# A change to a kernel

A Trainium2 kernel in raw Bass. Each change is traced through the code before it is run; then its result is given, and at the end why.

## The inputs

From the reference program:

~~~python
kernel_name = 'mk_early_fusion_d1_tok_img1024_r4_daef81'
~~~

The reference program's inputs, by name, type and shape:

~~~text
x: float32 [8, 1, 256, 256]
txt: float32 [8, 77, 256]
L0_attn_log_neg_real: float32 [64]
L0_attn_imag: float32 [64]
L0_attn_B_mat: float32 [64, 256]
L0_attn_C_mat: float32 [256, 64]
L0_attn_D: float32 [256]
L0_attn_gamma: float32 [256]
L0_attn_beta: float32 [256]
L0_ffn_gate_w: float32 [8, 256]
L0_ffn_gate_b: float32 [8]
L0_ffn_w1: float32 [8, 256, 1024]
L0_ffn_b1: float32 [8, 1024]
L0_ffn_w2: float32 [8, 1024, 256]
L0_ffn_b2: float32 [8, 256]
~~~

## The kernel

This version passes the check below. Parts that the changes do not touch are left out, as marked.

~~~python
from contextlib import ExitStack
import concourse.bass as bass
from concourse import mybir
F32, F16, BF16 = mybir.dt.float32, mybir.dt.float16, mybir.dt.bfloat16
I32, U32 = mybir.dt.int32, mybir.dt.uint32
ALU, ACT, AX = mybir.AluOpType, mybir.ActivationFunctionType, mybir.AxisListType
P = 128
BATCH, IMG, TXT, D = 8, 256, 77, 256
L = IMG + TXT
NTOK = BATCH * L
NTXT = BATCH * TXT
IMG_TILES = BATCH * IMG // P
TXT_TILES = -(-NTXT // P)
TXT_LAST = NTXT - (TXT_TILES - 1) * P
NT = IMG_TILES + TXT_TILES
STATE = 64
E, HID, TOPK = 8, 1024, 2
KD, KH = D // P, HID // P
SLOT_TILES = (TOPK * NTOK + E * (P - 1)) // P
ROWS = NTOK + P
MID = NTOK // 2
XW = D + E
EPS = 1e-5
TWO_PI = 6.283185307179586
PI_A = 6.28125
PI_B = 0.0019350051879882812
PI_C = TWO_PI - PI_A - PI_B
ROUND = 12582912.0
X_SCALE = 2.0 ** 9
TINY = 2.0 ** -60
BST_RING = 8
UNROLL = 20
PEEL = 2
LOOPS = (SLOT_TILES - PEEL - 4) // UNROLL
REST = range(PEEL + LOOPS * UNROLL, SLOT_TILES)
X_RING = 5
PACK = 8
def build(nc, t, out):
    with ExitStack() as ctx:
        def sb(name, shape, dt=F32):
            return ctx.enter_context(nc.sbuf_tensor(name, shape, dt))
        def sem(name):
            return ctx.enter_context(nc.semaphore(name))
# ... lines 44 to 53 left out
        ARENA = 18216
# ... lines 55 to 74 left out
        def w_buf(e):
            return e % 2 if e < E - 1 else 0
        def w_turn(e):
            return e // 2 + 1 if e < E - 1 else E // 2 + 1
        def w1_stage(e):
            return w1_buf[w_buf(e)]
        def w2_stage(e):
            return w2_buf[w_buf(e)]
# ... lines 83 to 113 left out
        pick = [take(NT, E) for _ in range(2)]
        slot_f, tile_f = take(TOPK, NT), take(TOPK, NT)
        picked = take(E, NT, dt=BF16, bytes_each=2)
        assert cursor[0] <= tables_end
        cursor[0] = 0
        onehot_slot = take(2 * NT, P, dt=F16, bytes_each=2)
        onehot_tile = take(2 * NT, SLOT_TILES, dt=F16, bytes_each=2)
        cursor[0] = 0
        h_act = [take(HID) for _ in range(2)]
# ... lines 123 to 131 left out
        iota_slot = sb("iota_slot", [P, P], F16)
        iota_tile = sb("iota_tile", [P, SLOT_TILES])
        token_val = sb("token_val", [P, NT])
        valid = sb("valid", [P, NT])
        prefix_w = sb("prefix_w", [P, P], BF16)
# ... lines 137 to 146 left out
        tr = [sb(f"tr{i}", [P, NT]) for i in range(3)]
        within_f = sb("within_f", [P, TOPK, NT], F16)
        ssm = sb("ssm", [P, 40])
        wmax = sb("wmax", [P, E, 3])
# ... lines 151 to 156 left out
        bank = [ctx.enter_context(nc.psum_tensor(f"bank{i}", [P, 512], F32)) for i in range(8)]
# ... lines 158 to 162 left out
        xn_dram = nc.dram_tensor("xn_rows", [ROWS, XW], F32, kind="Internal").ap()
# ... lines 164 to 168 left out
        v_step = sem("v_step")
# ... lines 170 to 187 left out
        y_psum, y_read = sem("y_psum"), sem("y_read")
        beta_done, txt_beta = sem("beta_done"), sem("txt_beta")
        angle_done, factors_done = sem("angle_done"), sem("factors_done")
        decay_done = sem("decay_done")
# ... lines 192 to 203 left out
        picked_done, rank_psum = sem("picked_done"), sem("rank_psum")
        onehots_done, onehot_pool, slot_psum = sem("onehots_done"), sem("onehot_pool"), sem("slot_psum")
        slots_done = sem("slots_done")
        b2_in = sem("b2_in")
        held = sem("held")
        x_idx, y_idx = sem("x_idx"), sem("y_idx")
        tile_onehot = sem("tile_onehot")
        x_here = [sem(f"x_here{i}") for i in range(X_RING)]
        x_turned = sem("x_turned")
# ... lines 213 to 218 left out
        TXTG = "text"
        PARTS = {"t0": (0, 2), "t1": (2, 4), "t2": (4, 5)}
        BACKS = {b + 1: [b] for b in range(BATCH)}
        for part, (k0, k1) in PARTS.items():
            BACKS[-(-min(k1 * P, NTXT) // TXT)].append(part)
        BACK = [g for step in sorted(BACKS) for g in BACKS[step]]
        FRONT = [TXTG] + list(range(BATCH))
        def group(g):
            if g == TXTG:
                return TXT_TILES, IMG_TILES, h_txt, u_txt
            if g in PARTS:
                k0, k1 = PARTS[g]
                return k1 - k0, IMG_TILES + k0, h_txt[:, k0:k1, :], u_txt[:, k0:k1, :]
            return 2, 2 * g, h[g % 3], u[g % 3]
        def f_no(g):
            return 1 if g in PARTS else FRONT.index(g) + 1
        def b_no(g):
            return BACK.index(g) + 1
        def segments(g):
            k0, k1 = PARTS[g]
            for k in range(k0, k1):
                for b in range(BATCH):
                    lo, hi_ = max(k * P, b * TXT), min((k + 1) * P, (b + 1) * TXT)
                    if lo < hi_:
                        yield k, lo - k * P, hi_ - k * P, b * L + IMG + lo - b * TXT
        N_SEG = sum(len(list(segments(g))) for g in PARTS)
        def wait_rows_out(eng):
            for i in range(3):
                eng.wait_ge(h1_out[i], 16 * len(range(i, BATCH, 3)))
                eng.wait_ge(xn_out[i], 16 * len(range(i, BATCH, 3)))
            eng.wait_ge(rest_out, 16 * (2 + 2 * N_SEG))
        def over_slots(x):
            return x.rearrange("p (a j) -> p a j", a=1).broadcast_to([P, NT, SLOT_TILES])
        def per_token(x):
            return x.rearrange("p (t a) -> p t a", a=1).broadcast_to([P, NT, SLOT_TILES])
        block = ctx.enter_context(nc.Block())
        @block.sync
        def _(sp):
            sp.dma_start(small[:, 0:16], t["cols"]).then_inc(cols_in, 16)
            def load_x(b):
                if b >= 1:
                    sp.wait_ge(diffs_done, b)
                sp.dma_start(x_top, t["x"][b, 0:IMG, :].rearrange("(k p) w -> p k w", p=P)).then_inc(x_in, 16)
                sp.dma_start(x_below, t["x"][b, 1:IMG + 1, :].rearrange("(k p) w -> p k w", p=P)).then_inc(x_in, 16)
            def frees(e):
                return e - 1 if e < E - 1 else e
            def load_w1(e):
                if e >= 2:
                    sp.wait_ge(lo1_done, frees(e))
                sp.dma_start(w1_stage(e), t["w1"][e].rearrange("(k p) h -> p k h", p=P)).then_inc(w1_in[w_buf(e)], 16)
            def load_w2(e):
                if e >= 2:
                    sp.wait_ge(lo2_done, frees(e))
                sp.dma_start(w2_stage(e), t["w2"][e].rearrange("(k p) o -> p k o", p=P)).then_inc(w2_in[w_buf(e)], 16)
# ... lines 273 to 284 left out
            sp.dma_start(xn_dram[NTOK:ROWS, :], zeros).then_inc(rest_out, 16)
            for name, dst in (("gateb_row", gateb_row), ("iota_slot", iota_slot[:, :]), ("iota_tile", iota_tile[:, :]),
                              ("token_val", token_val[:, :]), ("valid", valid[:, :]), ("prefix_w", prefix_w[:, :]),
                              ("ones_w", ones_w[:, :]), ("desc", desc[:, :]), ("pad_row", pad_row[:, :]),
                              ("ones_f", ones_f[:, :])):
                sp.dma_start(dst, t[name]).then_inc(consts2_in, 16)
            def store(g, dst, src, txt_src, ready, signal):
                sp.wait_ge(ready, b_no(g))
                if g in PARTS:
                    for k, p0, p1, row in segments(g):
                        sp.dma_start(dst[row:row + p1 - p0, 0:D], txt_src[p0:p1, k, :]).then_inc(rest_out, 16)
                else:
                    sp.dma_start(dst[L * g:L * g + IMG, 0:D].rearrange("(k p) d -> p k d", p=P),
                                 src(g)).then_inc(signal[g % len(signal)], 16)
            for step in range(BATCH + 2):
                if step + 2 < BATCH:
                    load_x(step + 2)
                for g in BACKS.get(step - 1, []):
                    store(g, xn_dram, lambda b: u[b % 3], u_txt, xn_done, xn_out)
                nxt = step + 2 if step + 2 < E - 1 else E - 1 if step == E - 2 else None
                if nxt is not None:
                    load_w1(nxt)
                    load_w2(nxt)
                for g in BACKS.get(step, []):
                    store(g, out, lambda b: h[b % 3], h_txt, h1_done, h1_out)
            sp.wait_ge(gates_done, 1)
# ... lines 311 to 317 left out
        def _(pool):
            G = nc.gpsimd
            n = [0]
            def link(ins):
                n[0] += 1
                ins.then_inc(p_step, 1)
                pool.wait_ge(p_step, n[0])
            def per_column(x, k):
                return x.rearrange("p (a d) -> p a d", a=1).broadcast_to([P, k, D])
            G.memset(h_txt[96:P, TXT_TILES - 1, :], 0.0).then_inc(txt_zeroed, 1)
            pool.wait_ge(txt_zeroed, 1)
            G.memset(zeros, 0.0).then_inc(zeroed, 1)
            pool.wait_ge(zeroed, 1)
            link(G.memset(turned_txt[:, NTXT:], 0.0))
            link(G.memset(mhalf[:, :], -0.5))
            def rstd_of(g, which, no):
                k, t0, _, _ = group(g)
                pool.wait_ge(stats_done[which], no)
                link(G.tensor_scalar(vpe[:, which, t0:t0 + k], mv[:, which, t0:t0 + k, 1], EPS, None, ALU.add))
                ins = G.tensor_tensor(rstd[:, which, t0:t0 + k], vpe[:, which, t0:t0 + k], mhalf[:, 0:k], ALU.pow)
                if which == 1 or g == TXTG:
                    ins.then_inc(rstd_done[which], 1)
                    return
                link(ins)
                link(G.tensor_scalar(vpe[:, which, t0:t0 + k], mv[:, which, t0:t0 + k, 0], -1.0, None, ALU.mult))
                G.tensor_tensor(shift[:, which // 2, t0:t0 + k], vpe[:, which, t0:t0 + k], rstd[:, which, t0:t0 + k],
                                ALU.mult).then_inc(rstd_done[which], 1)
            def diffs(b):
                pool.wait_ge(x_in, 32 * (b + 1))
                if b >= 1:
                    pool.wait_ge(sum_done, b)
                G.tensor_tensor(corner[:, 0, :, :], x_top[:, :, 0:D], x_below[:, :, 1:D + 1], ALU.subtract)
                G.tensor_tensor(corner[:, 1, :, :], x_below[:, :, 0:D], x_top[:, :, 1:D + 1],
                                ALU.subtract).then_inc(diffs_done, 1)
            def sums(b):
                pool.wait_ge(abs_done, b + 1)
                if b >= 3:
                    pool.wait_ge(h1_out[b % 3], 16 * (b // 3))
                    pool.wait_ge(xn_done, b_no(b - 3))
                G.tensor_tensor(h[b % 3], corner[:, 0, :, :], corner[:, 1, :, :], ALU.add).then_inc(sum_done, 1)
            def add_beta(g):
                k, _, hg, _ = group(g)
                pool.wait_ge(u_done, f_no(g))
                G.tensor_tensor(hg, hg, per_column(beta_row, k), ALU.add
                                ).then_inc(txt_beta if g == TXTG else beta_done, 1)
            def turn(b):
                pool.wait_ge(state_done, b + 1)
                if b >= 1:
                    pool.wait_ge(y_psum, b_no(b - 1))
                link(G.tensor_tensor(turned, state[:, 0:IMG], out_table[:, 0:IMG], ALU.mult))
                G.tensor_tensor(turned_txt[:, TXT * b:TXT * (b + 1)], state[:, IMG:L], out_table[:, IMG:L],
                                ALU.mult).then_inc(turned_done, 1)
            def factors():
                def col(i):
                    return ssm[:, i:i + 1]
                def op(dst, x, y, alu):
                    link(G.tensor_tensor(dst, x, y, alu))
                q, r, cos_1, sin_1 = col(0), col(1), col(5), col(4)
                theta, top, bottom = small[:, 1:2], small[:, 2:3], small[:, 3:4]
                re, im, den, cr, ci, tmp = (col(i) for i in (10, 11, 12, 13, 14, 15))
                pool.wait_ge(angle_done, 1)
                op(re, cos_1, r, ALU.mult)
                link(G.tensor_scalar(re, re, -1.0, None, ALU.add))
                op(im, sin_1, r, ALU.mult)
                op(den, q, q, ALU.mult)
                op(tmp, theta, theta, ALU.mult)
                op(den, den, tmp, ALU.add)
                op(den, den, mhalf[:, 0:1], ALU.pow)
                op(den, den, den, ALU.mult)
                op(cr, im, theta, ALU.mult)
                op(tmp, re, q, ALU.mult)
                op(cr, cr, tmp, ALU.subtract)
                op(cr, cr, den, ALU.mult)
                op(ci, im, q, ALU.mult)
                op(tmp, re, theta, ALU.mult)
                op(ci, ci, tmp, ALU.add)
                op(ci, ci, den, ALU.mult)
                link(G.tensor_scalar(ci, ci, -1.0, None, ALU.mult))
                op(col(16), ci, bottom, ALU.mult)
                op(tmp, cr, top, ALU.mult)
                op(col(16), col(16), tmp, ALU.add)
                op(col(17), ci, top, ALU.mult)
                op(tmp, cr, bottom, ALU.mult)
                G.tensor_tensor(col(17), col(17), tmp, ALU.subtract).then_inc(factors_done, 1)
            def largest(e):
                pool.wait_ge(squares_done, 2 * (e + 1))
                if e == 0:
                    pool.wait_ge(b1_max, 1)
                G.partition_all_reduce(wmax_all[:, e, :], wmax[:, e, :], P,
                                       bass.bass_isa.ReduceOp.max).then_inc(max_all, 1)
            diffs(0)
            sums(0)
            rstd_of(TXTG, 0, 1)
            diffs(1)
            rstd_of(0, 0, 2)
            factors()
            link(G.memset(decay, 1.0))
            G.tensor_scalar(decay, decay, ssm[:, 1:2], None, ALU.mult).then_inc(decay_done, 1)
            pool.wait_ge(consts_in, 16 * N_CONST)
            flat_diag = diag.rearrange("p k c -> p (k c)")
            link(G.tensor_scalar(flat_diag, flat_diag, 1.0, None, ALU.add))
            G.tensor_tensor(diag, diag, ident[:, :].rearrange("p (a c) -> p a c", a=1).broadcast_to([P, KD, P]),
                            ALU.mult).then_inc(diag_done, 1)
            sums(1)
            add_beta(TXTG)
            largest(0)
            for step in range(BATCH + 1):
                front, backs = step < BATCH, BACKS.get(step, [])
                if front:
                    add_beta(step)
                for g in backs:
                    rstd_of(g, 1, b_no(g))
                if 0 < step and step + 1 < BATCH:
                    sums(step + 1)
                if front:
                    turn(step)
                for g in backs:
                    rstd_of(g, 2, b_no(g))
                if step + 1 < BATCH:
                    rstd_of(step + 1, 0, f_no(step + 1))
                if step + 1 < E - 1:
                    largest(step + 1)
                if step == E - 1:
                    largest(E - 1)
                if step + 2 < BATCH:
                    diffs(step + 2)
            pool.wait_ge(consts2_in, 16 * N_CONST2)
            pool.wait_ge(tile_onehot, 1)
            k2 = slice(NT, 2 * NT)
            G.tensor_tensor(onehot_tile[:, k2, :], onehot_tile[:, k2, :], per_token(token_val[:, :]),
                            ALU.mult).then_inc(onehot_pool, 1)
            def hold():
                pool.sem_inc(held, 1)
            def gather_x(j, r):
                G.tensor_copy(token_index[:, r:r + 1], slot_token[:, bass.ds(j, 1)]).then_inc(x_idx, 1)
                pool.wait_ge(x_idx, j + 1)
                hold()
                G.indirect_dma_start(x_slot[r], None, xn_dram,
                                     bass.IndirectOffsetOnAxis(ap=token_index[:, r:r + 1], axis=0)
                                     ).then_inc(x_here[r], 16)
            def scatter(j, s, first=False):
                column = token_index[:, X_RING + s:X_RING + s + 1]
                G.tensor_copy(column, slot_token[:, bass.ds(j, 1)]).then_inc(y_idx, 1)
                pool.wait_ge(y_idx, j + 1)
                hold()
                pool.wait_ge(y_done, j + 1)
                hold()
                if not first:
                    pool.wait_ge(y_out, j * 16)
                    hold()
                G.indirect_dma_start(out, bass.IndirectOffsetOnAxis(ap=column, axis=0),
                                     y_gated[s], None, compute_op=ALU.add).then_inc(y_out, 16)
            def pool_step(j, s, r, first=False, x=True):
                if x:
                    gather_x(j + X_RING - 1, (r + X_RING - 1) % X_RING)
                scatter(j, s, first)
            pool.wait_ge(slots_done, 1)
            wait_rows_out(pool)
            pool.wait_ge(gates_out, 16 * (BATCH + N_SEG))
            for j in range(X_RING - 1):
                gather_x(j, j)
            for j in range(PEEL):
                pool_step(j, j, j, first=j == 0)
            with pool.Fori(0, LOOPS) as i:
                for k in range(UNROLL):
                    pool_step(i * UNROLL + (PEEL + k), k % 2, (PEEL + k) % X_RING)
            for j in REST:
                pool_step(j, j % 2, j % X_RING, x=j + X_RING - 1 < SLOT_TILES)
            pool.wait_ge(y_out, 16 * SLOT_TILES)
        @block.scalar
        def _(act):
            A = nc.scalar
            n = [0]
            def link(ins):
                n[0] += 1
                ins.then_inc(a_step, 1)
                act.wait_ge(a_step, n[0])
# ... lines 495 to 502 left out
            def absolute(b):
                act.wait_ge(diffs_done, b + 1)
                A.activation(corner, corner, ACT.Abs).then_inc(abs_done, 1)
            def copy_ut_txt():
                for i in range(KD * 2):
                    kd, part = i // 2, i % 2
                    lo, hi_ = (0, 4) if part == 0 else (4, 5)
                    act.wait_ge(ut_txt, i + 1)
                    A.activation(u_t_txt[:, kd, lo:hi_, :], ps_ut[:, 0:(hi_ - lo) * P].rearrange(
                        "p (a c) -> p a c", c=P), ACT.Copy).then_inc(ut_txt_done, 1)
            def copy_ut(b):
                act.wait_ge(ut_psum, f_no(b))
                if b >= 1:
                    act.wait_ge(y_psum, b_no(b - 1))
                A.activation(u_t, ps_ut[:, :].rearrange("p (k a c) -> p k a c", k=KD, a=2),
                             ACT.Copy).then_inc(ut_done, 1)
            def normalise1(b):
                _, t0, hb, ub = group(b)
                act.wait_ge(rstd_done[0], f_no(b))
                if b >= 3:
                    act.wait_ge(xn_out[b % 3], 16 * (b // 3))
                    act.wait_ge(xnt_psum, b_no(b - 3))
                for a in range(2):
                    ins = A.activation(ub[:, a, :], hb[:, a, :], ACT.Identity, bias=shift[:, 0, t0 + a:t0 + a + 1],
                                       scale=rstd[:, 0, t0 + a:t0 + a + 1])
                ins.then_inc(u_done, 1)
            def normalise3(g):
                k, t0, hg, ug = group(g)
                act.wait_ge(rstd_done[2], b_no(g))
                for a in range(k):
                    ins = A.activation(ug[:, a, :], hg[:, a, :], ACT.Identity, bias=shift[:, 1, t0 + a:t0 + a + 1],
                                       scale=rstd[:, 2, t0 + a:t0 + a + 1])
                ins.then_inc(xn_done, 1)
            def copy_xnt(g):
                k = group(g)[0]
                i = b_no(g)
                act.wait_ge(xnt_psum, i)
                if i > 1:
                    act.wait_ge(logits_done, i - 1)
                src = ps_xnt[:, :].rearrange("p (k a c) -> p k a c", k=KD, a=2)
                A.activation(xn_t[:, :, 0:k, :], src[:, :, 0:k, :], ACT.Copy).then_inc(xnt_done, 1)
            def square_sums(e, which):
                if which == 0:
                    act.wait_ge(w1_in[w_buf(e)], 16 * w_turn(e))
                    A.activation(w1_parts[:, e, 0], w1_stage(e), ACT.Square,
                                 accum_out=wmax[:, e, 0:1]).then_inc(squares_done, 1)
                else:
                    act.wait_ge(w2_in[w_buf(e)], 16 * w_turn(e))
                    A.activation(w2_parts[:, e, :, 0, :], w2_stage(e), ACT.Square,
                                 accum_out=wmax[:, e, 1:2]).then_inc(squares_done, 1)
            def high1(e):
                act.wait_ge(scale_done, e + 1)
                A.activation(w1_parts[:, e, 0], w1_stage(e), ACT.Copy, scale=wsc[:, e, 0:1]).then_inc(hi1_done, 1)
            def high2(e):
                A.activation(w2_parts[:, e, :, 0, :], w2_stage(e), ACT.Copy, scale=wsc[:, e, 1:2]).then_inc(hi2_done, 1)
# ... lines 558 to 563 left out
            for step in range(BATCH + 2):
                e = step if step < E - 1 else E - 1 if step == BATCH else None
                sq = step + 1 if step + 1 < E - 1 else E - 1 if step == E - 1 else None
                if step == 0:
                    copy_ut(0)
# ... lines 569 to 573 left out
                if step == BATCH:
                    for g in BACKS[step - 1]:
                        normalise3(g)
                        copy_xnt(g)
                if e is not None:
                    high1(e)
                if step > BATCH:
                    for g in BACKS[BATCH]:
                        normalise3(g)
                    copy_xnt(BACKS[BATCH][0])
                    high2(E - 1)
                    for g in BACKS[BATCH][1:]:
                        copy_xnt(g)
                if 0 < step < BATCH:
                    copy_ut(step)
                if step < BATCH:
                    for g in BACKS.get(step - 1, []):
                        normalise3(g)
                if 0 < step and step + 1 < BATCH:
                    absolute(step + 1)
                if e is not None and step < BATCH:
                    high2(e)
                before = BACKS.get(step - 1, []) if step < BATCH else []
                for g in before[:1]:
                    copy_xnt(g)
# ... lines 599 to 606 left out
            act.wait_ge(gates_done, 1)
            for g in PARTS:
                for k, p0, p1, row in segments(g):
                    act.dma_start(xn_dram[row:row + p1 - p0, D:XW], r_a[p0:p1, IMG_TILES + k, :]).then_inc(gates_out, 16)
            def hold():
                act.sem_inc(held, 1)
            def x_high(j, s):
                act.wait_ge(x_turned, j + 1)
                A.activation(x_hi[s], ps_x[s][:, 0:D].rearrange("p (k c) -> p k c", k=KD), ACT.Copy,
                             scale=X_SCALE).then_inc(xhi_done, 1)
            def relu(j, s, half, e):
                act.wait_ge(mm1_done, j * 2 + (half + 1))
                hold()
                for c in range(4 * half, 4 * half + 4):
                    ins = A.activation(h_act[s][:, c * P:(c + 1) * P],
                                       ps_h[s][half][:, (c % 4) * P:(c % 4 + 1) * P], ACT.Relu,
                                       bias=b1_scaled[:, bass.ds(e, 1), c], scale=hsc[:, 2, bass.ds(e, 1)])
                ins.then_inc(relu_done, 1)
            def act_step(j, s, x=True):
                e = act.value_load(tile_expert[0:1, bass.ds(j, 1)], min_val=0, max_val=E - 1)
                relu(j, s, 0, e)
                relu(j, s, 1, e)
                if x:
                    x_high(j + 2, s)
# ... lines 631 to 641 left out
        def _(pe):
            def turn_txt():
                pe.wait_ge(u_done, 1)
                for i in range(KD * 2):
                    kd, part = i // 2, i % 2
                    lo, hi_ = (0, 4) if part == 0 else (4, 5)
                    if i:
                        pe.wait_ge(ut_txt_done, i)
# ... lines 650 to 655 left out
            def turn_u(b):
                pe.wait_ge(u_done, f_no(b))
                if b >= 1:
                    pe.wait_ge(ut_done, b)
                for kd in range(KD):
                    for a in range(2):
                        ins = pe.transpose(ps_ut[:, (2 * kd + a) * P:(2 * kd + a + 1) * P],
                                           u[b % 3][:, a, kd * P:(kd + 1) * P], ident[:, :])
                ins.then_inc(ut_psum, 1)
            def project_in(b):
                pe.wait_ge(ut_done, b + 1)
                if b >= 1:
                    pe.wait_ge(drive_done, b)
                for kd in range(KD):
                    pe.matmul(ps_v[:, 0:IMG], b_t[:, kd, :], u_t[:, kd, :, :].rearrange("p a c -> p (a c)"),
                              start=(kd == 0), stop=(kd == KD - 1))
                flat = u_t_txt.rearrange("p k a c -> p k (a c)")
                for kd in range(KD):
                    ins = pe.matmul(ps_v[:, IMG:L], b_t[:, kd, :], flat[:, kd, TXT * b:TXT * (b + 1)],
                                    start=(kd == 0), stop=(kd == KD - 1))
                ins.then_inc(v_psum, 1)
            def project_out(g):
                i = b_no(g) - 1
                k = group(g)[0]
                if g in PARTS:
                    k0, k1 = PARTS[g]
                    src, u_src = turned_txt[:, k0 * P:k1 * P], u_t_txt[:, :, k0:k1, :]
                    pe.wait_ge(turned_done, -(-min(k1 * P, NTXT) // TXT))
                else:
                    src, u_src = turned, u_t
                    pe.wait_ge(turned_done, g + 1)
# ... lines 687 to 692 left out
                    pe.matmul(ps_y[i % 2][:, a * D:(a + 1) * D], src[:, a * P:(a + 1) * P], c_t,
                              start=True, stop=False, skip_group_check=True)
                    for kd in range(KD):
                        ins = pe.matmul(ps_y[i % 2][:, a * D + kd * P:a * D + (kd + 1) * P], u_src[:, kd, a, :],
                                        diag[:, kd, :], start=False, stop=(kd == KD - 1), skip_group_check=True)
                ins.then_inc(y_psum, 1)
            def logits(g):
                i = b_no(g)
                k, t0, _, xn = group(g)
                pe.wait_ge(xn_done, i)
                if i > 1:
                    pe.wait_ge(xnt_done, i - 1)
                for kd in range(KD):
                    for a in range(k):
                        ins = pe.transpose(ps_xnt[:, (2 * kd + a) * P:(2 * kd + a + 1) * P],
                                           xn[:, a, kd * P:(kd + 1) * P], ident[:, :])
                ins.then_inc(xnt_psum, 1)
                pe.wait_ge(xnt_done, i)
                for a in range(k):
                    for kd in range(KD):
                        ins = pe.matmul(ps_logit[:, (t0 + a) * E:(t0 + a + 1) * E], xn_t[:, kd, a, :], gate_t[:, kd, :],
                                        start=(kd == 0), stop=(kd == KD - 1))
                ins.then_inc(logits_done, 1)
            pe.wait_ge(consts_in, 16 * N_CONST)
            turn_txt()
            for step in range(BATCH + 2):
                if step < BATCH:
                    turn_u(step)
                    project_in(step)
                for g in BACKS.get(step - 1, []):
                    logits(g)
                for g in BACKS.get(step + 1, []):
                    project_out(g)
            pe.wait_ge(consts2_in, 16 * N_CONST2)
            pe.wait_ge(picked_done, 1)
            flat = picked.rearrange("p e t -> p (e t)")
            pe.matmul(ps_rank[:, 0:NT * E], prefix_w[:, :], flat, start=True, stop=True)
            pe.matmul(ps_rank[:, NT * E:2 * NT * E], ones_w[:, :], flat, start=True, stop=True).then_inc(rank_psum, 1)
            pe.wait_ge(onehots_done, 1)
            for k in range(2 * NT):
                if k == NT:
                    pe.wait_ge(onehots_done, 2)
                    pe.wait_ge(onehot_pool, 1)
                if k == NT + 2 * NT // 3:
                    pe.wait_ge(onehots_done, 3)
                ins = pe.matmul(ps_slot[:, 0:SLOT_TILES], onehot_slot[:, k, :], onehot_tile[:, k, :],
                                start=(k == 0), stop=(k == 2 * NT - 1))
            ins.then_inc(slot_psum, 1)
            def turn_x(j, s, r, cycle):
                pe.wait_ge(x_here[r], cycle * 16 + 16)
                for kd in range(KD):
                    ins = pe.transpose(ps_x[s][:, kd * P:(kd + 1) * P], x_slot[r][:, kd * P:(kd + 1) * P], ident[:, :])
                ins.then_inc(x_turned, 1)
            def pack(j):
                return pe.value_load(tile_packed[0:1, bass.ds(j, 1)], min_val=0, max_val=E ** PACK - 1)
            def lowest(packed):
                return pe.snap(packed % E, min_val=0, max_val=E - 1)
            def dropped(packed):
                return pe.snap(packed // E, min_val=0, max_val=E ** (PACK - 1) - 1)
            def start1(j):
                pe.wait_ge(xlo_done, j + 1)
            def chunk1(s, e, c):
                o = ps_h[s][c // 4][:, (c % 4) * P:(c % 4 + 1) * P]
                cols = slice(c * P, (c + 1) * P)
                for kd in range(KD):
                    hi_w = w1_parts[:, bass.ds(e, 1), 0, kd, cols].rearrange("p a c -> p (a c)")
                    lo_w = w1_parts[:, bass.ds(e, 1), 1, kd, cols].rearrange("p a c -> p (a c)")
                    pe.matmul(o, hi_w, x_hi[s][:, kd, :], start=(kd == 0), stop=False)
                    pe.matmul(o, hi_w, x_lo[s][:, kd, :], start=False, stop=False)
                    ins = pe.matmul(o, lo_w, x_hi[s][:, kd, :], start=False, stop=(kd == KD - 1))
                if c % 4 == 3:
                    ins.then_inc(mm1_done, 1)
            def start2(j, half):
                pe.wait_ge(split_done, j * 2 + (half + 1))
            def chunk2(s, e, c):
                both = w2_parts[:, bass.ds(e, 1), c, :, :].rearrange("p a k o -> p (a k o)")
                hi_w = w2_parts[:, bass.ds(e, 1), c, 0, :].rearrange("p a o -> p (a o)")
                pe.matmul(ps_out[s][:, 0:2 * D], h_hi[s][:, c, :], both, start=(c == 0), stop=False,
                          skip_group_check=True)
                ins = pe.matmul(ps_out[s][:, 0:D], h_lo[s][:, c, :], hi_w, start=False, stop=(c == KH - 1),
                                skip_group_check=True)
                if c == KH - 1:
                    ins.then_inc(mm2_done, 1)
            def pe_step(j, s, r, cycle, e2, e1, x=True):
                if e1 is not None:
                    start1(j + 1)
                for c in range(KH):
                    if e1 is not None:
                        chunk1(1 - s, e1, c)
                    if c % (KH // 2) == 0:
                        start2(j, c // (KH // 2))
                    chunk2(s, e2, c)
                    if c == 1 and x:
                        turn_x(j + 2, s, r, cycle)
# ... lines 787 to 819 left out
        def _(dve):
            V = nc.vector
            n = [0]
            def link(ins):
                n[0] += 1
                ins.then_inc(v_step, 1)
                dve.wait_ge(v_step, n[0])
            def col(i):
                return ssm[:, i:i + 1]
# ... lines 829 to 831 left out
            link(V.tensor_scalar(col(22), col(22), ROUND, None, ALU.subtract))
            link(V.scalar_tensor_tensor(col(23), col(22), -PI_A, theta, ALU.mult, ALU.add))
            link(V.scalar_tensor_tensor(col(23), col(22), -PI_B, col(23), ALU.mult, ALU.add))
            link(V.scalar_tensor_tensor(col(23), col(22), -PI_C, col(23), ALU.mult, ALU.add))
            link(V.tensor_scalar(col(20), col(23), 0.5, None, ALU.mult))
            V.tensor_scalar(col(21), col(20), TWO_PI / 4, None, ALU.add).then_inc(trig_in, 1)
            def stats(g, which, src):
                k, t0, _, _ = group(g)
                for a in range(k):
                    ins = V.bn_stats(bst[:, which, (t0 + a) % BST_RING, :], src[:, a, :])
                link(ins)
                for a in range(k):
                    ins = V.bn_aggr(mv[:, which, t0 + a, :], bst[:, which, (t0 + a) % BST_RING, :])
                ins.then_inc(stats_done[which], 1)
            def limit(b):
                dve.wait_ge(sum_done, b + 1)
                V.tensor_scalar(h[b % 3], h[b % 3], 1.0, None, ALU.min).then_inc(h_done, 1)
                dve.wait_ge(h_done, b + 1)
            def normalise_text():
                dve.wait_ge(rstd_done[0], 1)
                for a in range(TXT_TILES):
                    k = IMG_TILES + a
                    ins = V.tensor_scalar(u_txt[:, a, :], h_txt[:, a, :], mv[:, 0, k, 0:1], rstd[:, 0, k:k + 1],
                                          ALU.subtract, ALU.mult)
                ins.then_inc(u_done, 1)
            def centre(g):
                k, t0, _, ug = group(g)
                dve.wait_ge(y_psum, b_no(g))
                x = ps_y[(b_no(g) - 1) % 2][:, 0:k * D].rearrange("p (a d) -> p a d", d=D)
                stats(g, 1, x)
                dve.wait_ge(stats_done[1], b_no(g))
                for a in range(k):
                    ins = V.scalar_tensor_tensor(ug[:, a, :], x[:, a, :], mv[:, 1, t0 + a, 0:1], gamma_row,
                                                 ALU.subtract, ALU.mult)
                ins.then_inc(y_read, 1)
            def add_h(g):
                k, t0, hg, ug = group(g)
                dve.wait_ge(rstd_done[1], b_no(g))
                if g in PARTS:
                    dve.wait_ge(txt_beta, 1)
                else:
                    dve.wait_ge(beta_done, g + 1)
                dve.wait_ge(y_read, b_no(g))
                for a in range(k):
                    ins = V.scalar_tensor_tensor(hg[:, a, :], ug[:, a, :], rstd[:, 1, t0 + a:t0 + a + 1], hg[:, a, :],
                                                 ALU.mult, ALU.add)
                ins.then_inc(h1_done, 1)
            def stats2(g):
                dve.wait_ge(h1_done, b_no(g))
                stats(g, 2, group(g)[2])
            def recur(b):
                dve.wait_ge(v_psum, b + 1)
                if b == 0:
                    dve.wait_ge(tables_done, 1)
                    dve.wait_ge(decay_done, 1)
                V.tensor_tensor(drive, ps_v[:, 0:L], in_table, ALU.mult).then_inc(drive_done, 1)
                dve.wait_ge(drive_done, b + 1)
                if b >= 1:
                    dve.wait_ge(turned_done, b)
                V.tensor_tensor_scan(state, decay, drive, 0.0, ALU.mult, ALU.add).then_inc(state_done, 1)
            def largest_b1():
                link(V.tensor_tensor(b1_scaled[:, :, :], b1_cols[:, :, :], b1_cols[:, :, :], ALU.mult))
                V.tensor_reduce(wmax[:, :, 2], b1_scaled[:, :, :], AX.X, ALU.max).then_inc(b1_max, 1)
            def scale(e):
                dve.wait_ge(max_all, e + 1)
                link(V.tensor_scalar(pow2[:, e, :].bitcast(I32), wmax_all[:, e, :].bitcast(I32), 1, 0x7F800000,
                                     ALU.logical_shift_right, ALU.bitwise_and))
                link(V.tensor_scalar(pow2[:, e, :], pow2[:, e, :], 2.0 ** (64 - 13), TINY * 2.0 ** -13,
                                     ALU.mult, ALU.max))
                V.reciprocal(wsc[:, e, :], pow2[:, e, :]).then_inc(scale_done, 1)
            def low1(e):
                dve.wait_ge(hi1_done, e + 1)
                V.scalar_tensor_tensor(w1_parts[:, e, 1], w1_stage(e), wsc[:, e, 0:1], w1_parts[:, e, 0],
                                       ALU.mult, ALU.subtract).then_inc(lo1_done, 1)
            def low2(e):
                dve.wait_ge(hi2_done, e + 1)
                V.scalar_tensor_tensor(w2_parts[:, e, :, 1, :], w2_stage(e), wsc[:, e, 1:2], w2_parts[:, e, :, 0, :],
                                       ALU.mult, ALU.subtract).then_inc(lo2_done, 1)
            def tables():
# ... lines 911 to 960 left out
            dve.wait_ge(txt_in, 32)
            stats(TXTG, 0, h_txt)
            limit(0)
            stats(0, 0, h[0])
# ... lines 965 to 976 left out
            for step in range(1, BATCH + 1):
                backs = BACKS.get(step, [])
                for g in backs:
                    centre(g)
# ... lines 981 to 1000 left out
            def over_e(x):
                return x.rearrange("p (t a) -> p t a", a=1).broadcast_to([P, NT, E])
            def over_t(x):
                return x.rearrange("p (a e) -> p a e", a=1).broadcast_to([P, NT, E])
# ... lines 1005 to 1010 left out
            dve.wait_ge(shifted, 1)
            link(V.scalar_tensor_tensor(r_c, r_a, 0.0, over_t(desc[:, :]), ALU.is_equal, ALU.mult))
            link(V.tensor_reduce(tr[0][:, :], r_c, AX.X, ALU.max))
            link(V.tensor_tensor(pick[0], r_c, over_e(tr[0][:, :]), ALU.is_equal))
            dve.wait_ge(exped, 1)
            link(V.scalar_tensor_tensor(r_c, pick[0], -2.0, r_b, ALU.mult, ALU.add))
            link(V.tensor_reduce(tr[0][:, :], r_c, AX.X, ALU.max))
            link(V.tensor_tensor(r_a, r_c, over_e(tr[0][:, :]), ALU.is_equal))
            link(V.tensor_tensor(r_a, r_a, over_t(desc[:, :]), ALU.mult))
            link(V.tensor_reduce(tr[0][:, :], r_a, AX.X, ALU.max))
            link(V.tensor_tensor(pick[1], r_a, over_e(tr[0][:, :]), ALU.is_equal))
            link(V.tensor_tensor(r_c, pick[0], pick[1], ALU.add))
            V.tensor_tensor(picked.rearrange("p e t -> p t e"), r_c, over_e(valid[:, :]),
                            ALU.mult).then_inc(picked_done, 1)
            link(V.tensor_reduce(tr[0][:, :], r_b, AX.X, ALU.add))
            link(V.reciprocal(tr[1][:, :], tr[0][:, :]))
            link(V.tensor_tensor(r_b, r_b, over_e(tr[1][:, :]), ALU.mult))
            V.tensor_tensor(r_a, r_b, r_c, ALU.mult).then_inc(gates_done, 1)
            dve.wait_ge(gates_done, 1)
            dve.wait_ge(rank_psum, 1)
            total = ps_rank[:, NT * E:2 * NT * E]
            cum, before = cmp8[:, 0:NT, :].rearrange("p a b -> p (a b)"), cmp8[:, NT:2 * NT, :].rearrange("p a b -> p (a b)")
            link(V.tensor_tensor_scan(cum, ones_f[:, :], total, 0.0, ALU.mult, ALU.add))
            link(V.tensor_tensor(before, cum, total, ALU.subtract))
            cum_e = cum.rearrange("p (e t) -> p e t", t=NT)
            before_e = before.rearrange("p (e t) -> p e t", t=NT)
            count, tiles, tiles_cum, base = (small[:, 32 + E * i:32 + E * (i + 1)] for i in range(4))
            link(V.tensor_tensor(count, cum_e[:, :, NT - 1], before_e[:, :, 0], ALU.subtract))
            link(V.tensor_scalar(tiles, count, 1.0 / P, 127.0 / 256.0, ALU.mult, ALU.add))
            link(V.tensor_scalar(tiles, tiles, ROUND, ROUND, ALU.add, ALU.subtract))
            link(V.tensor_tensor_scan(tiles_cum, ones_f[:, 0:E], tiles, 0.0, ALU.mult, ALU.add))
            link(V.tensor_tensor(base, tiles_cum, tiles, ALU.subtract))
            link(V.scalar_tensor_tensor(base, base, float(P), before_e[:, :, 0], ALU.mult, ALU.subtract))
            link(V.tensor_tensor(before, before, ps_rank[:, 0:NT * E], ALU.add))
            slot_of = r_c[:, :, :]
            link(V.tensor_tensor(slot_of, before_e.rearrange("p e t -> p t e"), over_t(base), ALU.add))
            for c in range(TOPK):
                link(V.tensor_tensor(pick[c][:, :, :], pick[c][:, :, :], slot_of, ALU.mult))
                link(V.tensor_reduce(slot_f[:, c, :], pick[c][:, :, :], AX.X, ALU.add))
            link(V.tensor_scalar(tile_f, slot_f, 1.0 / P, -127.0 / 256.0, ALU.mult, ALU.add))
            link(V.tensor_scalar(tile_f, tile_f, ROUND, ROUND, ALU.add, ALU.subtract))
            V.scalar_tensor_tensor(within_f[:, :, :], tile_f, -float(P), slot_f,
                                   ALU.mult, ALU.add)
            def slot_onehot(c, t0, t1):
                n = t1 - t0
                return V.tensor_tensor(onehot_slot[:, c * NT + t0:c * NT + t1, :],
                                       iota_slot[:, :].rearrange("p (a r) -> p a r", a=1).broadcast_to([P, n, P]),
                                       within_f[:, c, t0:t1].rearrange("p (t a) -> p t a", a=1)
                                       .broadcast_to([P, n, P]), ALU.is_equal)
            V.tensor_tensor(onehot_tile[:, NT:2 * NT, :], over_slots(iota_tile[:, :]), per_token(tile_f[:, 1, :]),
                            ALU.is_equal).then_inc(tile_onehot, 1)
            link(V.tensor_tensor(onehot_tile[:, 0:NT, :], over_slots(iota_tile[:, :]), per_token(tile_f[:, 0, :]),
                                 ALU.is_equal))
            V.tensor_tensor(onehot_tile[:, 0:NT, :], onehot_tile[:, 0:NT, :], per_token(token_val[:, :]), ALU.mult)
            slot_onehot(0, 0, NT).then_inc(onehots_done, 1)
            slot_onehot(1, 0, 2 * NT // 3).then_inc(onehots_done, 1)
            slot_onehot(1, 2 * NT // 3, NT).then_inc(onehots_done, 1)
            link(V.tensor_tensor(cmp8, iota_tile[:, :].rearrange("p (t a) -> p t a", a=1)
                                 .broadcast_to([P, SLOT_TILES, E]),
                                 tiles_cum.rearrange("p (a e) -> p a e", a=1).broadcast_to([P, SLOT_TILES, E]),
                                 ALU.is_ge))
            ends, ends2 = small[:, 128:128 + SLOT_TILES + PACK], small[:, 64:64 + SLOT_TILES + PACK]
            link(V.memset(small[:, 64:192], 0.0))
            link(V.tensor_reduce(ends[:, 0:SLOT_TILES], cmp8, AX.X, ALU.add))
            link(V.tensor_scalar(ends[:, 0:SLOT_TILES], ends[:, 0:SLOT_TILES], float(E - 1), None, ALU.min))
            V.tensor_copy(tile_expert[:, :], ends[:, 0:SLOT_TILES])
            n4, n2 = SLOT_TILES + PACK // 2, SLOT_TILES + PACK - 2
            link(V.scalar_tensor_tensor(ends2[:, 0:n2], ends[:, 1:n2 + 1], float(E), ends[:, 0:n2], ALU.mult, ALU.add))
            link(V.scalar_tensor_tensor(ends[:, 0:n4], ends2[:, 2:n4 + 2], float(E ** 2), ends2[:, 0:n4],
                                        ALU.mult, ALU.add))
            V.scalar_tensor_tensor(tile_packed[:, :], ends[:, 4:SLOT_TILES + 4], float(E ** 4), ends[:, 0:SLOT_TILES],
                                   ALU.mult, ALU.add)
            dve.wait_ge(slot_psum, 1)
            val, is_pos, is_pad = ps_slot[:, 0:SLOT_TILES], small[:, 192:192 + SLOT_TILES], small[:, 256:256 + SLOT_TILES]
            tok = small[:, 320:320 + SLOT_TILES]
            link(V.tensor_scalar(is_pos, val, 0.0, None, ALU.is_gt))
            link(V.tensor_scalar(is_pad, val, 0.0, pad_row[:, 0:1], ALU.is_equal, ALU.mult))
            link(V.scalar_tensor_tensor(tok, val, float(MID), is_pos, ALU.add, ALU.subtract))
            V.tensor_tensor(slot_token[:, :], tok, is_pad, ALU.add).then_inc(slots_done, 1)
            def x_low(j, s):
                dve.wait_ge(xhi_done, j + 1)
                V.scalar_tensor_tensor(x_lo[s], ps_x[s][:, 0:D].rearrange("p (k c) -> p k c", k=KD), X_SCALE, x_hi[s],
                                       ALU.mult, ALU.subtract).then_inc(xlo_done, 1)
            def split(j, s, half):
                dve.wait_ge(relu_done, j * 2 + (half + 1))
                a = h_act[s][:, half * 512:(half + 1) * 512].rearrange("p (k c) -> p k c", c=P)
                k = slice(4 * half, 4 * half + 4)
                V.tensor_copy(h_hi[s][:, k, :], a).then_inc(hi_done, 1)
                dve.wait_ge(hi_done, j * 2 + (half + 1))
                V.tensor_tensor(h_lo[s][:, k, :], a, h_hi[s][:, k, :], ALU.subtract).then_inc(split_done, 1)
            def scale_y(j, s, e):
                y_scale = hsc[:, 3, bass.ds(e, 1)]
                dve.wait_ge(mm2_done, j + 1)
                V.scalar_tensor_tensor(y_slot[s], ps_out[s][:, D:2 * D], y_scale,
                                       b2_rows[:, bass.ds(e, 1), :].rearrange("p a d -> p (a d)"),
                                       ALU.mult, ALU.add).then_inc(y_half, 1)
                dve.wait_ge(y_half, j + 1)
                V.scalar_tensor_tensor(y_slot[s], ps_out[s][:, 0:D], y_scale, y_slot[s],
                                       ALU.mult, ALU.add).then_inc(y_scaled, 1)
            def gate_y(j, s, r, e, early=False):
                dve.wait_ge(y_scaled, j + 1)
                if not early:
                    dve.wait_ge(y_out, j * 16 - 16)
                V.tensor_scalar(y_gated[s], y_slot[s], x_slot[r][:, bass.ds(e + D, 1)], None,
                                ALU.mult).then_inc(y_done, 1)
            def dve_step(j, s, r, early=False, nxt=True, x=True, nxt2=True):
                e = dve.value_load(tile_expert[0:1, bass.ds(j, 1)], min_val=0, max_val=E - 1)
                scale_y(j, s, e)
                if nxt:
                    split(j + 1, 1 - s, 1)
                gate_y(j, s, r, e, early)
                if x:
                    x_low(j + 3, 1 - s)
                if nxt2:
                    split(j + 2, s, 0)
# ... lines 1126 to 1140 left out
def kernel(x, txt, L0_attn_log_neg_real, L0_attn_imag, L0_attn_B_mat, L0_attn_C_mat, L0_attn_D, L0_attn_gamma,
# ... lines 1142 to 1148 left out
    def rows(v):
        return np.broadcast_to(a(v).reshape(1, -1), (P, a(v).size)).copy()
# ... lines 1151 to 1160 left out
    cols[:, 0] = np.tile(a(L0_attn_log_neg_real), 2)
    cols[:, 1] = np.tile(a(L0_attn_imag), 2)
    cols[:, 2] = half
    cols[:, 3] = ~half
    ts = {
# ... lines 1166 to 1176 left out
        "iota_slot": rows(np.arange(P, dtype=np.float16)),
        "iota_tile": rows(np.arange(SLOT_TILES, dtype=f)),
        "token_val": np.where(real, np.where(tok < MID, tok - MID, tok - MID + 1), 0).astype(f),
        "valid": real.astype(f),
        "prefix_w": np.triu(np.ones((P, P)), 1).astype(ml_dtypes.bfloat16),
# ... lines 1182 to 1189 left out
    aps = {k: nc.dram_tensor(f"in_{k}", v.shape, mybir.dt.from_np(v.dtype), kind="ExternalInput").ap()
           for k, v in ts.items()}
    out = nc.dram_tensor("out", (ROWS, D), F32, kind="ExternalOutput").ap()
# ... lines 1193 to 1196 left out
~~~

## The check

Each version is built for the chip and then run in the instruction-level simulator with its race detector on. The run must end, and the outputs must be finite and agree with the reference within bounds. A version can fail by a data race, a semaphore race, a deadlock, NaN or inf, wrong values, a read of memory that it has not written, or a refusal by the build. The simulator fills memory that was never written with NaN and refuses most reads of bytes that still belong to an earlier tile. The race detector takes semaphore waits and drains, with what follows from them, as order. Queue order serves between TensorE's matmuls and transposes, except in the row-tile case below; on another engine it does not order a compute instruction's write after an earlier compute instruction's read, whatever the distance. It also counts as data races, when nothing orders them, two engines on one PSUM bank and 32-partition quadrant, reads included; two matmuls from different row tiles of one tiling mode into one bank and quadrant; and two Pool instructions in which different Q7 cores both read or both write the same 16 partitions, the cores being counted from each operand's start partition. A wait on an engine's compute instruction covers its earlier compute instructions. Most reads of SBUF or PSUM bytes last written under another tensor's name are refused, padding included.

## Change 1, to the kernel above

~~~diff
--- before.py
+++ after.py
@@ -359,7 +359,7 @@
                 k, _, hg, _ = group(g)
                 pool.wait_ge(u_done, f_no(g))
                 G.tensor_tensor(hg, hg, per_column(beta_row, k), ALU.add
-                                ).then_inc(txt_beta if g == TXTG else beta_done, 1)
+                                ).then_inc(txt_beta if g in PARTS else beta_done, 1)
             def turn(b):
                 pool.wait_ge(state_done, b + 1)
                 if b >= 1:
@@ -419,7 +419,6 @@
             G.tensor_tensor(diag, diag, ident[:, :].rearrange("p (a c) -> p a c", a=1).broadcast_to([P, KD, P]),
                             ALU.mult).then_inc(diag_done, 1)
             sums(1)
-            add_beta(TXTG)
             largest(0)
             for step in range(BATCH + 1):
                 front, backs = step < BATCH, BACKS.get(step, [])
@@ -441,11 +440,15 @@
                     largest(E - 1)
                 if step + 2 < BATCH:
                     diffs(step + 2)
+                for g in BACKS.get(step + 1, []):
+                    if g in PARTS:
+                        add_beta(g)
             pool.wait_ge(consts2_in, 16 * N_CONST2)
-            pool.wait_ge(tile_onehot, 1)
-            k2 = slice(NT, 2 * NT)
-            G.tensor_tensor(onehot_tile[:, k2, :], onehot_tile[:, k2, :], per_token(token_val[:, :]),
-                            ALU.mult).then_inc(onehot_pool, 1)
+            for c in range(TOPK):
+                pool.wait_ge(tile_onehot, c + 1)
+                k = slice(c * NT, (c + 1) * NT)
+                G.tensor_tensor(onehot_tile[:, k, :], onehot_tile[:, k, :], per_token(token_val[:, :]),
+                                ALU.mult).then_inc(onehot_pool, 1)
             def hold():
                 pool.sem_inc(held, 1)
             def gather_x(j, r):
@@ -729,10 +732,11 @@
             pe.matmul(ps_rank[:, 0:NT * E], prefix_w[:, :], flat, start=True, stop=True)
             pe.matmul(ps_rank[:, NT * E:2 * NT * E], ones_w[:, :], flat, start=True, stop=True).then_inc(rank_psum, 1)
             pe.wait_ge(onehots_done, 1)
+            pe.wait_ge(onehot_pool, 1)
             for k in range(2 * NT):
                 if k == NT:
                     pe.wait_ge(onehots_done, 2)
-                    pe.wait_ge(onehot_pool, 1)
+                    pe.wait_ge(onehot_pool, 2)
                 if k == NT + 2 * NT // 3:
                     pe.wait_ge(onehots_done, 3)
                 ins = pe.matmul(ps_slot[:, 0:SLOT_TILES], onehot_slot[:, k, :], onehot_tile[:, k, :],
@@ -868,7 +872,7 @@
                 k, t0, hg, ug = group(g)
                 dve.wait_ge(rstd_done[1], b_no(g))
                 if g in PARTS:
-                    dve.wait_ge(txt_beta, 1)
+                    dve.wait_ge(txt_beta, list(PARTS).index(g) + 1)
                 else:
                     dve.wait_ge(beta_done, g + 1)
                 dve.wait_ge(y_read, b_no(g))
@@ -1057,11 +1061,9 @@
                                        iota_slot[:, :].rearrange("p (a r) -> p a r", a=1).broadcast_to([P, n, P]),
                                        within_f[:, c, t0:t1].rearrange("p (t a) -> p t a", a=1)
                                        .broadcast_to([P, n, P]), ALU.is_equal)
-            V.tensor_tensor(onehot_tile[:, NT:2 * NT, :], over_slots(iota_tile[:, :]), per_token(tile_f[:, 1, :]),
-                            ALU.is_equal).then_inc(tile_onehot, 1)
-            link(V.tensor_tensor(onehot_tile[:, 0:NT, :], over_slots(iota_tile[:, :]), per_token(tile_f[:, 0, :]),
-                                 ALU.is_equal))
-            V.tensor_tensor(onehot_tile[:, 0:NT, :], onehot_tile[:, 0:NT, :], per_token(token_val[:, :]), ALU.mult)
+            for c in range(TOPK):
+                V.tensor_tensor(onehot_tile[:, c * NT:(c + 1) * NT, :], over_slots(iota_tile[:, :]),
+                                per_token(tile_f[:, c, :]), ALU.is_equal).then_inc(tile_onehot, 1)
             slot_onehot(0, 0, NT).then_inc(onehots_done, 1)
             slot_onehot(1, 0, 2 * NT // 3).then_inc(onehots_done, 1)
             slot_onehot(1, 2 * NT // 3, NT).then_inc(onehots_done, 1)
~~~

### Trace

1. The diff, hunk by hunk.
 a. `add_beta`: the increment goes to `txt_beta` when `g in PARTS`, else to `beta_done`.
 b. `add_beta(TXTG)` before the Pool loop is removed.
 c. At the end of each Pool step, `add_beta(g)` runs for the text parts in `BACKS.get(step + 1, [])`; it touches slices of `h_txt` and reads `beta_row`.
 d. Pool multiplies both halves of `onehot_tile` by `token_val`, on `tile_onehot` 1 and 2, and raises `onehot_pool` twice.
 e. PE waits for `onehot_pool` 1 before k = 0 and 2 at k = NT.
 f. DVE `add_h` waits for `txt_beta` at the part's index plus 1.
 g. DVE writes both halves of `onehot_tile` in a two-trip loop with `tile_onehot` increments; one `link(...)` and one DVE multiply are removed.

2. Part steps. NTXT = 616 and TXT = 77. t0 ends at 256, ceil(256/77) = 4; t1 at 512, giving 7; t2 at 616, giving 8. So BACKS[4] = [3, t0], BACKS[7] = [6, t1], BACKS[8] = [7, t2]. The new Pool line therefore runs t0 after step 3, t1 after step 6 and t2 after step 7. Step 8 asks for BACKS[9], which is empty. Each part gets its beta once; h_txt tiles 0-1, 2-3 and 4 are covered.

3. Does `txt_beta` count correctly? Pool raises it to 1, 2, 3 in the order t0, t1, t2. `list(PARTS).index(g) + 1` gives 1, 2, 3. Only Pool raises it, and `TXTG` no longer reaches `add_beta`. `beta_done` still receives only groups 0 to 7, so `beta_done >= g + 1` keeps its meaning.

4. Could Pool and DVE wait on each other because beta comes later? At DVE step 4, `add_h(t0)` also waits for `rstd_done[1]` at b_no(t0), which Pool produces in step 4, after the new add at the end of step 3. The new wait is reached earlier on Pool than one already required. The add itself waits for `u_done` at f_no = 1, and Pool has by then passed f_no(3) = 5 in `add_beta(3)`. t1 and t2 have the same arrangement at 6/7 and 7/8. No cycle arises.

5. Bytes of `h_txt`: `normalise_text` reads all five tiles and its last instruction raises `u_done`; that wait covers the earlier DVE readers. While t1 gets its beta, stores and `normalise3` of t0 touch only tiles 0-1. The read and write of each part by `add_h` follow `txt_beta`. The operands are SBUF fp32 with k = 2, 2, 1, and `per_column` supplies k copies of D. `beta_row` is read at the end of step 7, behind `add_beta(7)`; no printed line overwrites it.

6. The Pool one-hot loop: c = 0 waits for `tile_onehot` 1 and works on tiles 0:21; c = 1 waits for 2 and works on 21:42. NT = 16 + 5 = 21, SLOT_TILES = (5328 + 1016) // 128 = 49. `token_val` is covered by the `consts2_in` wait in front. DVE no longer touches the first half after its `is_equal`, so there is no double multiply. Start partitions are 0 throughout, so each core stays on its own 16 partitions.

7. PE: k = 0 to 20 read the first half after `onehot_pool` 1 and `onehots_done` 1. At k = 21 it needs `onehot_pool` 2 and `onehots_done` 2; at k = 21 + 14 = 35, `onehots_done` 3. Producers never wait for PE here. The matmul's tile operand now comes from Pool, and the wait names Pool's completion. Closed.

8. The removed DVE lines and their waits. Before the change the order was: `within_f` written with no increment; second half of `onehot_tile` written; then `link(V.tensor_tensor(onehot_tile[:, 0:NT, :], ...` , whose `dve.wait_ge(v_step, n[0])` waited for a DVE instruction issued after `within_f`. That wait covered the `within_f` write and all reads of `tile_f` before `slot_onehot(0, 0, NT)` began. After the change there is no `dve.wait_ge` between `V.scalar_tensor_tensor(within_f[:, :, :], ...` and the first `slot_onehot`.

9. What orders the `within_f` read now? `slot_onehot` reads `within_f[:, c, t0:t1]`. The two new instructions increment `tile_onehot`, but only Pool waits for it; DVE waits for nothing Pool does here. The next DVE wait is the `link` on `cmp8`, after all three `slot_onehot` calls. The write-to-read pair thus rests on queue order with two instructions between. The Trainium skill's VectorE page says the engine's drain does not make a same-engine read-after-write safe, and reports that a semaphore or one intervening DVE op removed the stale read. So hardware would probably read good values here; the check, however, counts waits and drains as order. Elsewhere the code waits even with instructions in between: `gate_y` waits for `y_scaled`, DVE's own increment, after a `split`.

10. Is there also a write after a read? `tile_f` and `slot_f` come from `take`; then `cursor[0] = 0` and `onehot_slot` is taken from the start, 42 × 128 × 2 = 10752 bytes per partition. `take` and where `pick`, `slot_f` and `tile_f` start are left out, so the overlap is not certain. `within_f` being a separate `sb` tensor fits with `onehot_slot` overwriting those tables. If they overlap, `slot_onehot(0, ...)` overwrites `tile_f` while the two new `onehot_tile` instructions and the `within_f` instruction are its unwaited readers, and the check gives no queue order to such a write at any distance. Formerly the removed `link` closed this too.

11. Other orders after the removal: `cmp8` and `small` still follow a `link` chain, and the `tile_f` values were linked before `within_f`. `onehot_slot` goes to PE through `onehots_done`, whose waits cover the earlier DVE instructions. No value error follows in simulated queue order.

12. Weighing: the text part and the Pool/PE hand-over close by counts. The lost `link` leaves `within_f` written and read on DVE with no wait, on every schedule, and possibly `tile_f` read and overwritten. The forecast is a data race; the remaining doubt is whether the detector accepts the distance of two instructions for the read and whether the arena places `tile_f` apart.

Verdict before the run: it fails with a data race (chance of passing: 14 in 100).

### Result

The version failed with a data race.

~~~text
RaceCondition: Single-core race (core 0)
READ(within_f) without proper synchronization with prior op WRITE(within_f) which is DVE instruction #339, but this READ is only synchronized with DVE instructions through #338.
Prior Instruction I-13541 : DVE TensorScalarPtr wait:S[v_step]>=129 out=[dt.float16@within_f_set:[[42, 128], [1, 42]]] in=[dt.float32@arena_set+15358:[[18216, 128], [1, 42]], -128, dt.float32@arena_set+15316:[[18216, 128], [1, 42]]] op0=AluOpType.mult reverse0=False op1=AluOpType.add reverse1=False apply_transpose=False is_tensor_scalar_addr=False is_scalar_tensor_tensor=True is_tensor_tensor_scan=False negate_second_output=False 
Current Instruction I-13544 : DVE TensorTensor out=[dt.float16@arena_set:[[36432, 128], [1, 2688]]] in=[dt.float16@iota_slot_set:[[128, 128], [0, 21], [1, 128]], dt.float16@within_f_set:[[42, 128], [1, 21], [0, 128]]] op=AluOpType.is_equal  update:S[onehots_done]++1
~~~

## Trying a fix

Steps 8 and 9 found it. The `within_f` write is DVE #339 (I-13541); the reader, I-13544, is `slot_onehot(0, 0, NT)`, ordered only through #338. A wait must separate them; `link` on the write does so for all three reads and leaves the one-hot hand-over unchanged.

~~~diff
--- before.py
+++ after.py
@@ -1054,6 +1054,6 @@
             link(V.tensor_scalar(tile_f, slot_f, 1.0 / P, -127.0 / 256.0, ALU.mult, ALU.add))
             link(V.tensor_scalar(tile_f, tile_f, ROUND, ROUND, ALU.add, ALU.subtract))
-            V.scalar_tensor_tensor(within_f[:, :, :], tile_f, -float(P), slot_f,
-                                   ALU.mult, ALU.add)
+            link(V.scalar_tensor_tensor(within_f[:, :, :], tile_f, -float(P), slot_f,
+                                        ALU.mult, ALU.add))
             def slot_onehot(c, t0, t1):
                 n = t1 - t0
~~~

DVE now waits for its own `within_f` write before either one-hot loop begins, so all three reads follow it. Only DVE counts `v_step`, and `link` keeps that count. The message puts `slot_f` and `tile_f` at arena words 15316 and 15358, far beyond the 10752 bytes of `onehot_slot`, so step 10's overwrite does not arise. A later fault in the Pool and PE hand-over could have been hidden, but its counts close. Chance of passing: 92 in 100.

The patched version passed the check.

The run confirms that the waited `within_f` write clears the race and that no later fault hid behind it; the patched version was not run on a chip. The patch cures the fault and keeps the whole change. It also makes the two `onehot_tile` instructions, which do not read `within_f`, wait for that write; `dve.wait_ge(tile_onehot, TOPK)` before the first `slot_onehot` would be another place, untested. That only DVE counts `v_step` was read from the printed lines; some lines are left out.

## Why change 1 failed

The rule, from the check: on DVE only a wait or drain, with what follows from it, orders a read after a write. Before the change, `link(V.tensor_tensor(onehot_tile[:, 0:NT, :], over_slots...` waited on a later DVE instruction and so covered the `within_f` write. On a chip, by the VectorE page's measurement of one intervening DVE op, likely only the checker objects.

The trace in hindsight. Steps 8 and 9 decided it, with the right pair and the lost wait. Step 10 supposed, as a possibility, an overlap that is not there: "`onehot_slot` overwriting those tables" and "Formerly the removed `link` closed this too". `onehot_slot` takes the arena's first 2688 fp32 words, while the message places `slot_f` at word 15316 and `tile_f` at 15358, so there was no such overlap to close. Step 10 guessed at the left-out `take`. Step 7's "Producers never wait for PE here" overlooks `dve.wait_ge(rank_psum, 1)`, though PE raises that before it waits for the one-hots, so there is no cycle. The first run settles that the detector does not accept two intervening instructions for this read; the patched version's pass bears out the counts of steps 3, 6 and 7.

To carry over. When an instruction loses its wait or is moved, list every earlier read and write that this wait covered, and check that each later access that conflicts with one of them is still ordered, by another wait, a drain or what follows from them. Between TensorE's matmuls and transposes queue order serves too, except in the row-tile case that the check names.
